# A change to a kernel

A Trainium2 kernel in raw Bass for eight cores. Each change is traced through the code before it is run; then its result is given, and at the end why.

## The inputs

The reference program's inputs, by name, type and shape, before any split over the cores:

~~~text
x: float32 [16, 256, 128]
ctx_512: float32 [16, 1601, 64]
g_xattn: float32 [1]
g_ffn: float32 [1]
L0_xattn_Wk: float32 [128, 128]
L0_xattn_bk: float32 [128]
L0_xattn_Wq: float32 [128, 128]
L0_xattn_bq: float32 [128]
L0_xattn_Wv: float32 [128, 128]
L0_xattn_bv: float32 [128]
L0_xattn_Wck: float32 [64, 128]
L0_xattn_bck: float32 [128]
L0_xattn_Wcq: float32 [128, 128]
L0_xattn_bcq: float32 [128]
L0_xattn_Wcv: float32 [64, 128]
L0_xattn_bcv: float32 [128]
L0_xattn_Wp: float32 [128, 128]
L0_xattn_bp: float32 [128]
L0_ffn_rw1: float32 [128, 512]
L0_ffn_rb1: float32 [512]
L0_ffn_rw2: float32 [512, 8]
L0_ffn_rb2: float32 [8]
L0_ffn_w1: float32 [8, 128, 512]
L0_ffn_b1: float32 [8, 512]
L0_ffn_w2: float32 [8, 512, 128]
L0_ffn_b2: float32 [8, 128]
~~~

## The kernel

This version passes the check below. Parts that the changes do not touch are left out, as marked.

~~~python
from contextlib import ExitStack
import concourse.bass as bass
from concourse import mybir
from concourse.alu_op_type import AluOpType as ALU
F32 = mybir.dt.float32
F32R = mybir.dt.float32r
BF16 = mybir.dt.bfloat16
U32 = mybir.dt.uint32
ACT = mybir.ActivationFunctionType
AX_X = mybir.AxisListType.X
CORES = 8
P = 128
T = 256
C = 128
H = 16
D = C // H
GROUP = 4
GROUPS = H // GROUP
HEAD_ROWS = 4 * D
SHIFT, SHIFT_STEP = 3, 16
VW = D + 1
PAIR = 2
EPS = 1e-5
NEG = -1.0e37
DMA = 16
LEAD = 3
EARLY = 9
WARM_UP = 24
CROSS, SELF = 0, 1
def join_stats(nc, dve, stats, joined, mean, var_eps, joined_1, joined_2, eps_done, count):
    nc.vector.tensor_tensor(joined[:, :, 0:2], stats[:, :, 1:3], stats[:, :, 4:6], ALU.add)
    nc.vector.tensor_tensor(joined[:, :, 2], stats[:, :, 1], stats[:, :, 4], ALU.subtract).then_inc(joined_1, 1)
    dve.wait_ge(joined_1, count)
    nc.vector.tensor_scalar(mean, joined[:, :, 0], 0.5, None, ALU.mult)
    nc.vector.tensor_scalar(joined[:, :, 3], joined[:, :, 1], 1.0 / C, EPS, ALU.mult, ALU.add)
    nc.vector.scalar_tensor_tensor(joined[:, :, 4], joined[:, :, 2], 0.25, joined[:, :, 2], ALU.mult,
                                   ALU.mult).then_inc(joined_2, 1)
    dve.wait_ge(joined_2, count)
    nc.vector.tensor_tensor(var_eps, joined[:, :, 3], joined[:, :, 4], ALU.add).then_inc(eps_done, 1)
def layer(nc, x, ctx_t, w, k_rows, gate_rows, out):
    B = x.shape[0]
    CK, TC = ctx_t.shape[1:]
    NCH = -(-TC // P)
    TAIL = TC - (NCH - 1) * P
    KEYS = T + TC
    KW = T + NCH * P
    STEPS = (NCH - 1) // PAIR + 2
    assert (NCH - 1) % PAIR == 0
    NG = B * GROUPS
    ALL = NG * STEPS
    QUARTERS = 4
    QW = TC // QUARTERS
    LAST_W = TC - (QUARTERS - 1) * QW
    LAST_W += LAST_W % 2
    assert QW % 2 == 0 and LAST_W <= 512
    SCALE = float(D) ** -0.5
    BANKS = 3
    SUB = B * T // P
    E, HID = w["ffn_w"].shape[0], w["rw1"].shape[1]
    M, NE = HID // P, E + 1
    HALVED = 2
    WIDE_FROM = GROUP * (ALL - 10)
    SMALL_BANK = BANKS + 1
    def score_bank(number):
        if number >= WIDE_FROM:
            return (number - WIDE_FROM) % (BANKS + 1)
        s, k = divmod(number, GROUP)
        if k < BANKS:
            return k
        done, d = divmod(s - 1, STEPS)
        small = d in (1, STEPS - LEAD) or (done, d) in ((GROUPS, 2), (GROUPS, 3), (GROUPS + 1, 3), (GROUPS + 1, 4))
        return 0 if small else SMALL_BANK
    def bank_before(number):
        before = number - 1
        while score_bank(before) != score_bank(number):
            before -= 1
        return before
    def hidden_no(e, m, b):
        return b * HALVED * M + e * M + m if e < HALVED else B * HALVED * M + (e - HALVED) * M + m
    def parts_no(e, m, b):
        return b * M + m if e == 1 else B * M + (e - HALVED) * M + m
    UNITS = [("cross", qt, i, kc) for i in range(GROUP) for qt in range(2) for kc in range(QUARTERS)]
    UNITS += [("self", qt, i, 0) for qt in range(2) for i in (0, 2)]
    NU = len(UNITS)
    HEAD_UNITS = 2 * QUARTERS
    UNITS_AHEAD = [5, 3, 4, 5, 4, 5, 5, 5]
    assert len(UNITS_AHEAD) == STEPS and sum(UNITS_AHEAD) == NU
    QSLOTS = 3
    def ahead(s):
        n, pos = divmod(s + LEAD, STEPS)
        if n == 0:
            first, last = (EARLY + (NU - EARLY) * t // (STEPS - LEAD) for t in (s, s + 1))
        else:
            first, last = sum(UNITS_AHEAD[:pos]), sum(UNITS_AHEAD[:pos + 1])
        return n + 1, list(range(first, last))
    with ExitStack() as ctx:
        def sb(name, shape, dt=F32):
            return ctx.enter_context(nc.sbuf_tensor(name, shape, dt))
        def psum(name, shape):
            return ctx.enter_context(nc.psum_tensor(name, shape, F32))
        def sem(name):
            return ctx.enter_context(nc.semaphore(name))
# ... lines 103 to 112 left out
        up_hi, up_lo = sb("up_hi", [P, NE, HID], F32R), sb("up_lo", [P, NE, HID], F32R)
        down_hi, down_lo = sb("down_hi", [P, E, M, C], F32R), sb("down_lo", [P, E, M, C], F32R)
        fb = sb("fb", [P, w["fb"].shape[1]])
        up_b = fb[:, 0:NE * M].rearrange("p (e m) -> p e m", m=M)
        rw2_sb = fb[:, NE * M:NE * M + M * E].rearrange("p (m e) -> p m e", e=E)
        rb2_row, ffn_gate_in = fb[:, NE * M + M * E:NE * M + M * E + E], fb[:, NE * M + M * E + E:NE * M + M * E + E + 1]
        b2_cols = fb[:, NE * M + M * E + E + 1:NE * M + M * E + E + 1 + E]
        ffn_gate, expert_no = sb("ffn_gate", [P, 1]), sb("expert_no", [P, E])
        x_in, xn, xn_t = sb("x_in", [P, SUB, C]), sb("xn", [P, SUB, C]), sb("xn_t", [P, B * T])
# ... lines 122 to 124 left out
        LAST_ROWS = slice(CK - 1, P)
# ... lines 126 to 129 left out
        KEY_PARTS, QUERY_PARTS = (0, 0, 1), (0, 1, 0)
# ... lines 131 to 144 left out
        ps_y = psum("ps_y", [P, 2, T])
        ps_m = psum("ps_m", [P, 512])
        k_flat = k_parts[:, :, :].rearrange("p a n -> p (a n)")
        kx_flat = kx[:, :, :].rearrange("p g n -> p (g n)")
        q_flat = [t[:, :, :, :].rearrange("p i s n -> p (i s n)") for t in q]
        v_flat = [t[:, :, :, :].rearrange("p c h d -> p (c h d)") for t in v]
        probs_flat = probs[:, :, :, :].rearrange("p a i n -> p (a i n)")
        q_parts_flat = q_parts[:, :, :, :, :].rearrange("p b a s n -> p (b a s n)")
        later_k = probs_flat[:, 0:2 * KEYS].rearrange("p (a n) -> p a n", a=2)
        later_q = xn[:, 0:2, :].rearrange("p t c -> p (t c)")
        TR, HW = B * T, M * B * T
        def carve(flat, *widths):
            edges = [sum(widths[:k]) for k in range(len(widths) + 1)]
            assert edges[-1] <= flat.shape[1]
            return [flat[:, a:b] for a, b in zip(edges, edges[1:])]
        def by_m(flat):
            return flat.rearrange("p (m t) -> p m t", t=TR)
        assert (NG - 1) % QSLOTS == 1
        hid_router, acc, rows_n, y = carve(k_flat, HW, TR, TR, TR)
        hid = [by_m(hid_router), by_m(probs_flat[:, 0:HW])]
        hid_hi = [by_m(q_flat[n][:, 0:HW]) for n in (0, 2)]
        x_hi, x_lo = carve(q_parts_flat, TR, TR)
        hid_lo_0, hid_lo_1 = carve(kx_flat[:, 0:(GROUPS - 1) * KW], HW, HW)
        hid_lo = [by_m(hid_lo_0), by_m(hid_lo_1)]
        weighed, gates_t = carve(v_flat[0], 2 * TR, TR)
        weighed, gates_t = weighed.rearrange("p (a n) -> p a n", n=TR), gates_t[0:E, :]
        spread = [t.rearrange("p (e n) -> p e n", n=TR) for t in
                  carve(q_flat[(NG - 1) % QSLOTS].bitcast(F32), 2 * TR, 2 * TR) + carve(probs_flat[:, HW:2 * HW], 2 * TR, 2 * TR)]
        rows_n, y = (t.rearrange("p (t c) -> p t c", c=C) for t in (rows_n, y))
        logits, best, best_at, best_no, diff, half_tanh, prob, pick, gates = carve(
            xn_t[:, :], SUB * E, SUB * 8, SUB * 8, SUB * 2, SUB, SUB, 2 * SUB, 2 * SUB * E, SUB * E)
        logits, best, best_at, best_no, gates = (
            t.rearrange("p (t e) -> p t e", t=SUB) for t in (logits, best, best_at.bitcast(U32), best_no, gates))
        prob = prob.rearrange("p (k t) -> p k t", k=2)
        pick = pick.rearrange("p (k t e) -> p k t e", k=2, t=SUB)
        RING_H, RING_O = BANKS, BANKS + 1
        ps_h, ps_o = ps_a, ps_s
        ps_t = ps_y[:, :, :].rearrange("p s t -> p (s t)")
        out_banks = [ps_o[:, n, :] for n in range(BANKS)] + [ps_m[:, :]]
        last_banks = [ps_o[:, 0, :], ps_o[:, 1, :]]
        score_banks = [ps_s[:, n, :] for n in range(BANKS)] + [ps_a[:, 0, :], ps_m[:, :]]
        wc_in, wa_in, wb_in, x_loaded = sem("wc_in"), sem("wa_in"), sem("wb_in"), sem("x_loaded")
        ctx_loaded = [sem(f"ctx{b}_loaded") for b in range(B)]
        idents_zero, idents_set, mask_set = sem("idents_zero"), sem("idents_set"), sem("mask_set")
        half_set, head_mask_set, ones_set, pads_set, v_ones_set = (
            sem("half_set"), sem("head_mask_set"), sem("ones_set"), sem("pads_set"), sem("v_ones_set"))
        y_zeroed, rows_zeroed = sem("y_zeroed"), sem("rows_zeroed")
        gate_set, bp_gated_set, x_plus_set = sem("gate_set"), sem("bp_gated_set"), sem("x_plus_set")
        stats_done, joined_1, joined_2, eps_done = sem("stats_done"), sem("joined_1"), sem("joined_2"), sem("eps_done")
        rstd_done, xn_done, xnt_ps, xnt_done = sem("rstd_done"), sem("xn_done"), sem("xnt_ps"), sem("xnt_done")
        qk_ps, qk_hi, qk_lo = sem("qk_ps"), sem("qk_hi"), sem("qk_lo")
        cq_ps, cq_hi, cq_lo = sem("cq_ps"), sem("cq_hi"), sem("cq_lo")
        ck_ps, ck_hi, ck_lo = sem("ck_ps"), sem("ck_hi"), sem("ck_lo")
        cv_ps, cv_done, v_ps, v_done = sem("cv_ps"), sem("cv_done"), sem("v_ps"), sem("v_done")
        kx_in = [sem(f"kx{g}_in") for g in range(GROUPS)]
        q_rows_zeroed, shift_zeroed = sem("q_rows_zeroed"), sem("shift_zeroed")
        cross_rows_in, own_rows_in, rows_in = sem("cross_rows_in"), sem("own_rows_in"), sem("rows_in")
        first_spread, spread_done = sem("first_spread"), sem("spread_done")
        later_hi, later_lo, later_k_stored = sem("later_hi"), sem("later_lo"), sem("later_k_stored")
        first_own_in = sem("first_own_in")
        unit_ready, unit_reduced = sem("unit_ready"), sem("unit_reduced")
        neg_done, shift_hi, shift_lo = sem("neg_done"), sem("shift_hi"), sem("shift_lo")
        shift_ps, shift_t_done, shift_in = sem("shift_ps"), sem("shift_t_done"), sem("shift_in")
        scores_ready, exp_done, pv_done = sem("scores_ready"), sem("exp_done"), sem("pv_done")
        probs_masked = sem("probs_masked")
        y_copied, y_turned, y_rec_done, y_scaled, y_added = (
            sem("y_copied"), sem("y_turned"), sem("y_rec_done"), sem("y_scaled"), sem("y_added"))
        yt_ps, yt_done, out_ps = sem("yt_ps"), sem("yt_done"), sem("out_ps")
        w_loaded = sem("w_loaded")
        w_hi, w_split = sem("w_hi"), sem("w_split")
        x1_done = sem("x1_done")
        fb_in = sem("fb_in")
        rows_stats_done, rows_eps_done = sem("rows_stats_done"), sem("rows_eps_done")
        rows_joined_1, rows_joined_2 = sem("rows_joined_1"), sem("rows_joined_2")
        rows_rstd_done, rows_n_done, turned = sem("rows_rstd_done"), sem("rows_n_done"), sem("turned")
        small_set = sem("small_set")
        ffn_gate_set = sem("ffn_gate_set")
        x_hi_done, x_lo_done = sem("x_hi_done"), sem("x_lo_done")
        up_ready = sem("up_ready")
        silu_done, hid_hi_done, hid_lo_done = sem("silu_done"), sem("hid_hi_done"), sem("hid_lo_done")
        logits_ps, logits_done = sem("logits_ps"), sem("logits_done")
        best_done, at_done, diff_done = sem("best_done"), sem("at_done"), sem("diff_done")
        tanh_done, prob_done, pick_done = sem("tanh_done"), sem("prob_done"), sem("pick_done")
        picked, gates_done = sem("picked"), sem("gates_done")
        gates_ps, gates_t_done = sem("gates_ps"), sem("gates_t_done")
        gates_stored, spread_in = sem("gates_stored"), [sem(f"spread{j}_in") for j in range(E // 2)]
        down_ready, weighed_done, added = sem("down_ready"), sem("weighed_done"), sem("added")
        ffn_out_ps, y_done = sem("ffn_out_ps"), sem("y_done")
        last_weighed, sum_ps, sum_added = sem("last_weighed"), sem("sum_ps"), sem("sum_added")
        y_stored = sem("y_stored")
        NCK = -(-TC // 512)
        NCV = -(-NCH // 4)
        LATER_COLS = [slice(0, T)] + [slice(T + n * 512, T + min((n + 1) * 512, TC)) for n in range(NCK)]
        LATER_AT = [2, 8, 11, 14, 16]
        assert len(LATER_AT) == len(LATER_COLS)
        CV_BANK = NCV + len(LATER_COLS)
        WEIGHED_AT = [(5, 1), (5, 3), (6, 1), (6, 3), (7, 2), (8, 0)]
        CV_AT = list(range(18, 30))
        ROUTER_STEPS = [ALL - 5, ALL - 4]
        block = ctx.enter_context(nc.Block())
        @block.sync
        def _(sp):
            def load_later_keys(g):
                rows = slice(g * GROUP * D, (g + 1) * GROUP * D)
                for a, part in enumerate(KEY_PARTS):
                    sp.dma_start(kx[a:P:4, g, 0:KEYS].bitcast(F32), k_rows[rows, part, :]).then_inc(kx_in[g], DMA)
            def load_keys(g, cols, done):
                rows = slice(g * GROUP * D, (g + 1) * GROUP * D)
                for a, part in enumerate(KEY_PARTS):
                    if done is kx_in[0] and a == 2 and cols.start == T:
                        sp.wait_ge(ck_lo, NCK)
                    if a == 0:
                        sp.wait_ge(ones_set, g + 1)
                    sp.dma_start(kx[a:P:4, g, cols].bitcast(F32), k_parts[rows, part, cols]).then_inc(done, DMA)
            def load_query_rows(n, kinds, done):
                b, g = divmod(n, GROUPS)
                rows = slice(g * GROUP * D, (g + 1) * GROUP * D)
                for a, part in enumerate(QUERY_PARTS):
                    sp.dma_start(q_rows[a:P:4, kinds, :].bitcast(F32), q_parts[rows, b, part, kinds, :].bitcast(F32)).then_inc(done, DMA)
            def load_queries(n):
                sp.wait_ge(spread_done, n)
                if n == 1:
                    sp.wait_ge(first_spread, GROUP)
                if n == GROUPS:
                    sp.wait_ge(later_lo, 1)
                load_query_rows(n, slice(0, 2), rows_in)
            def store_shift(n):
                sp.wait_ge(shift_t_done, n + 1)
                dst = q[n % QSLOTS][SHIFT:P:SHIFT_STEP, :, :, :].bitcast(F32).rearrange("p i s n -> p (i s n)")
                sp.dma_start(dst, shift_t[:, :].bitcast(F32)).then_inc(shift_in, DMA)
            def load_weights(e):
                if e == 0:
                    sp.wait_ge(ck_ps, B * NCK)
                    sp.wait_ge(cv_ps, B * NCV)
                else:
                    sp.wait_ge(w_split, e)
                src = w["rw1"] if e == 0 else w["ffn_w"][e - 1]
                sp.dma_start(w_raw[:, 0:src.shape[1]], src).then_inc(w_loaded, DMA)
# ... lines 283 to 291 left out
            sp.wait_ge(cq_lo, 1)
            load_query_rows(0, slice(CROSS, CROSS + 1), cross_rows_in)
            sp.wait_ge(ck_hi, NCK)
            load_keys(0, slice(T, KEYS), kx_in[0])
            for b in range(1, B):
                sp.wait_ge(cv_ps, NCV)
                sp.dma_start(ctx_in[0:CK, :], ctx_t[b]).then_inc(ctx_loaded[b], DMA)
            sp.wait_ge(qk_lo, 1)
            load_query_rows(0, slice(SELF, SELF + 1), own_rows_in)
            load_keys(0, slice(0, T), first_own_in)
            load_keys(1, slice(0, KEYS), kx_in[1])
            load_queries(1)
            for n, cols in enumerate(LATER_COLS):
# ... lines 305 to 307 left out
            for g in range(2, GROUPS):
                load_keys(g, slice(0, KEYS), kx_in[g])
            load_queries(2)
            load_weights(0)
# ... lines 312 to 335 left out
        def _(pe):
            read_by = {}
            def after_read(bank, reader, count):
                if bank in read_by:
                    pe.wait_ge(*read_by[bank])
                read_by[bank] = (reader, count)
# ... lines 342 to 368 left out
            def unit(n, u):
# ... lines 370 to 393 left out
                else:
                    own = slice(qt * P, (qt + 1) * P)
                    both = out.rearrange("p (h n) -> p h n", n=T)
                    pe.matmul(both[:, :, own], ident_b[:, :], mask_q[:, :].unsqueeze(1).broadcast_to([P, 2, P]),
                              start=True, stop=False, skip_group_check=True)
                    for h in range(2):
                        mm = pe.matmul(both[:, h, 0:(qt + 1) * P], q_n[:, i + h, SELF, own], kx[:, g, 0:(qt + 1) * P],
                                       start=False, stop=(h == 1), skip_group_check=True)
                mm.then_inc(unit_ready, 1)
            def pv(s):
# ... lines 404 to 418 left out
                for c in range(PAIR if d < STEPS - 1 else 1):
                    t = PAIR * d + c
                    for i in range(GROUP):
# ... lines 422 to 426 left out
                        elif t == NCH:
                            mm = pe.matmul(y_i[:, SELF, :], v_i, p_i[:, T:2 * T], start=True, stop=False)
                        else:
                            mm = pe.matmul(y_i[:, SELF, P:T], v_i, p_i[:, 0:P], start=False, stop=True)
                mm.then_inc(pv_done, 1)
            def shift_job(n):
                pe.wait_ge(shift_lo, n + 1)
                after_read("m", shift_t_done, n + 1)
                pe.transpose(ps_m[:, 0:P], shift[:, 0:P].bitcast(F32),
                             ident[:, :]).then_inc(shift_ps, 1)
            def turn_y(n):
                pe.wait_ge(y_copied, n + 1)
                after_read("m", y_scaled, n + 1)
                for st in range(2):
                    for t in range(2):
                        at = (2 * st + t) * P
                        mm = pe.transpose(ps_m[:, at:at + P], y_raw[:, st, t * P:(t + 1) * P], ident[:, :])
                mm.then_inc(y_turned, 1)
            def turn_heads(b):
                pe.wait_ge(y_added, GROUPS * (b + 1))
                after_read("m", x1_done, b + 1)
                for t in range(2):
                    mm = pe.transpose(ps_m[:, t * P:(t + 1) * P], y_tok[:, b, t, :], ident[:, :])
                mm.then_inc(yt_ps, 1)
            def project(b):
                pe.wait_ge(yt_done, b + 1)
                for t in range(2):
                    mm = pe.matmul(ps_m[:, T + t * C:T + (t + 1) * C], y_t[:, t * P:(t + 1) * P], wp, start=True, stop=True)
                mm.then_inc(out_ps, 1)
            def ck_job(b, n, name, bank):
                after_read(name, *((ck_lo, n + 1) if b == 0 else (later_hi, n + 2)))
                k0, k1 = n * 512, min((n + 1) * 512, TC)
                pe.matmul(bank[:, 0:k1 - k0], wc[:, 0:C], ctx_in[:, k0:k1], start=True, stop=True).then_inc(ck_ps, 1)
            def cv_chunk(b, ch, name, bank):
                n, at = divmod(ch, 4)
                if at == 0:
                    after_read(name, cv_done, b * NCV + n + 1)
                keys = P if ch < NCH - 1 else TAIL
                mm = pe.matmul(bank[0:keys, at * C:(at + 1) * C], ctx_in[:, ch * P:ch * P + keys],
                               wc[:, C:2 * C], start=True, stop=True)
                if at == 3 or ch == NCH - 1:
                    mm.then_inc(cv_ps, 1)
            def qk_job(b, name, bank):
                after_read(name, *((qk_lo, 1) if b == 0 else (later_hi, 1)))
                tokens = xn_t[:, b * T:(b + 1) * T]
                pe.matmul(bank[:, 0:T], wq, tokens, start=True, stop=True)
                pe.matmul(bank[:, T:2 * T], wk, tokens, start=True, stop=True).then_inc(qk_ps, 1)
            def turn_rows(b):
                pe.wait_ge(rows_n_done, b + 1)
                after_read("m", x_lo_done, b + 1)
                for t in range(2):
                    mm = pe.transpose(ps_m[:, t * P:(t + 1) * P], rows_n[:, 2 * b + t, :], ident[:, :])
                mm.then_inc(turned, 1)
            def up(e, m, b=0):
# ... lines 481 to 489 left out
                if b == 0 and m == 0:
                    pe.wait_ge(w_split, e + 1)
                cols = slice(m * P, (m + 1) * P)
                rows = slice(b * T, (b + 1) * T) if e < HALVED else slice(0, TR)
                bank = ps_h[:, (n + 1) % RING_H, 0:rows.stop - rows.start]
                pe.matmul(bank, up_hi[:, e, cols], x_hi[:, rows], start=True, stop=False)
                pe.matmul(bank, up_lo[:, e, cols], x_hi[:, rows], start=False, stop=False)
                if e < HALVED and m == 0:
                    pe.wait_ge(x_lo_done, b + 1)
                pe.matmul(bank, up_hi[:, e, cols], x_lo[:, rows], start=False, stop=True).then_inc(up_ready, 1)
            def router_down(b, t):
                if b == 0 and t == 0:
                    pe.wait_ge(fb_in, DMA)
                    pe.wait_ge(y_copied, NG)
                if t == 0:
                    pe.wait_ge(silu_done, hidden_no(0, M - 1, b) + 1)
                t += 2 * b
                for m in range(M):
                    mm = pe.matmul(ps_t[:, t * E:(t + 1) * E], hid[0][:, m, t * P:(t + 1) * P],
                                   rw2_sb[:, m, :], start=(m == 0), stop=(m == M - 1))
                if t % 2 == 1:
                    mm.then_inc(logits_ps, 1)
            def down(e, m, b=0):
                pe.wait_ge(hid_hi_done, parts_no(e, m, b) + 1)
                if m == 0:
                    if e > RING_O:
                        pe.wait_ge(weighed_done, e - RING_O)
                    elif e == 1:
                        pe.wait_ge(exp_done, GROUP * ALL)
                rows = slice(b * T, (b + 1) * T) if e < HALVED else slice(0, TR)
                bank, hs = out_banks[(e - 1) % RING_O][:, rows], e % 2
                pe.matmul(bank, down_hi[:, e - 1, m, :], hid_hi[hs][:, m, rows], start=(m == 0), stop=False)
                pe.matmul(bank, down_lo[:, e - 1, m, :], hid_hi[hs][:, m, rows], start=False, stop=False)
                pe.wait_ge(hid_lo_done, parts_no(e, m, b) + 1)
                mm = pe.matmul(bank, down_hi[:, e - 1, m, :], hid_lo[hs][:, m, rows], start=False, stop=(m == M - 1))
                if m == M - 1 and (e >= HALVED or b == B - 1):
                    mm.then_inc(down_ready, 1)
            def transpose_gates():
                pe.wait_ge(gates_done, 1)
                for t in range(SUB):
                    mm = pe.transpose(ps_t[0:E, t * P:(t + 1) * P], gates[:, t, :], ident[:, :])
                mm.then_inc(gates_ps, 1)
            def turn_sum():
                pe.wait_ge(added, E - 2)
                for t in range(SUB):
                    rows = slice(t * P, (t + 1) * P)
                    mm = pe.transpose(ps_t[:, rows], acc[:, rows], ident[:, :])
                mm.then_inc(sum_ps, 1)
            def turn_last():
                pe.wait_ge(weighed_done, E - 1)
                for b in range(B):
                    pe.wait_ge(last_weighed, b + 1)
                    for t in range(2 * b, 2 * b + 2):
                        rows = slice(t * P, (t + 1) * P)
                        mm = pe.transpose(last_banks[b][:, (t - 2 * b) * P:(t - 2 * b + 1) * P], weighed[:, E % 2, rows], ident[:, :])
                    mm.then_inc(ffn_out_ps, 1)
            s_bank = [(("s", n), ps_s[:, n, :]) for n in range(BANKS)]
            a_bank = [(("a", n), ps_a[:, n, :]) for n in range(BANKS)]
            pe.wait_ge(idents_zero, 3)
            for _ in range(WARM_UP):
                pe.matmul(ps_m[:, :], mask_q[:, :], mask_q[:, :].unsqueeze(1).broadcast_to([P, 4, P]), start=True, stop=True)
            pe.wait_ge(idents_set, 2)
            pe.wait_ge(xn_done, 1)
            after_read("m", xnt_done, 1)
            for t in range(SUB):
                mm = pe.transpose(ps_m[:, t * P:(t + 1) * P], xn[:, t, :], ident[:, :])
            mm.then_inc(xnt_ps, 1)
            pe.wait_ge(xnt_done, 1)
            pe.wait_ge(wa_in, DMA)
            after_read(a_bank[1][0], cq_lo, 1)
            pe.matmul(a_bank[1][1], wcq, xn_t[:, :], start=True, stop=True).then_inc(cq_ps, 1)
            pe.wait_ge(wc_in, DMA)
# ... lines 562 to 569 left out
            for t in range(SUB):
                mm = pe.matmul(ps_m[:, t * C:(t + 1) * C], xn_t[:, t * P:(t + 1) * P], wv, start=True, stop=True)
            mm.then_inc(v_ps, 1)
            for u in range(NU):
# ... lines 574 to 614 left out
                if s in ROUTER_STEPS:
                    up(0, ROUTER_STEPS.index(s))
                pv(s)
            up(0, RING_H - 1)
            turn_y(NG - 1)
            up(0, RING_H)
            up(1, 0)
            turn_heads(B - 1)
            up(1, 1)
            project(B - 1)
            up(1, 2)
            up(1, 3)
            router_down(0, 0)
            router_down(0, 1)
            down(1, 0)
            down(1, 1)
            turn_rows(1)
            down(1, 2)
            down(1, 3)
            for e in range(HALVED):
                for m in range(M):
                    up(e, m, 1)
            for t in range(2):
                router_down(1, t)
            for e in range(HALVED, NE):
                for m in range(M):
                    if e < E:
                        up(e, m)
                    elif m < M - 1:
                        for n in (0, 1) if m == 0 else (m + 1,):
                            up(e, n)
                    if e == 3 and m == 2:
                        transpose_gates()
                    down(e - 1, m, B - 1 if e == HALVED else 0)
            for m in range(M):
                down(E, m)
            turn_sum()
            turn_last()
        @block.scalar
        def _(act):
            def exp(s, k):
                number, i, d = GROUP * s + k, k, s % STEPS
                if k == 0 and s >= 2:
                    act.wait_ge(pv_done, s - 1)
                act.wait_ge(scores_ready, number + 1)
                n = PAIR * T if d < STEPS - 1 else P
                act.activation(probs[:, s % 2, i, 0:n], score_banks[score_bank(number)][:, 0:n], ACT.Exp, scale=SCALE).then_inc(exp_done, 1)
            def copy_y(n):
                act.wait_ge(pv_done, STEPS * (n + 1))
                if n >= 1:
                    act.wait_ge(y_turned, n)
                act.activation(y_raw[:, :, :], ps_y[:, :, :], ACT.Copy).then_inc(y_copied, 1)
            def copy_heads(b):
                act.wait_ge(yt_ps, b + 1)
                if b > 0:
                    act.wait_ge(out_ps, b)
                act.activation(y_t[:, :], ps_m[:, 0:T], ACT.Copy).then_inc(yt_done, 1)
            def shift_rows(n):
                act.wait_ge(shift_ps, n + 1)
                if n > 0:
                    act.wait_ge(shift_in, n * DMA)
                act.activation(shift_t[:, :], ps_m[:, 0:P], ACT.Copy).then_inc(shift_t_done, 1)
            def ck(n, bank):
                act.wait_ge(ck_ps, n + 1)
                k0, k1 = n * 512, min((n + 1) * 512, TC)
                act.activation(k_parts[:, 0, T + k0:T + k1].bitcast(F32R), bank[:, 0:k1 - k0], ACT.Copy).then_inc(ck_hi, 1)
            def cv(b, n, bank):
                act.wait_ge(cv_ps, b * NCV + n + 1)
                full = min(4 * n + 4, NCH - 1) - 4 * n
                a = None
                if full > 0:
                    a = act.activation(v[b][:, 4 * n:4 * n + full, :, 0:D],
                                       bank[:, 0:full * C].rearrange("p (a h d) -> p a h d", h=H, d=D), ACT.Copy)
                if 4 * n + 4 >= NCH:
                    a = act.activation(v[b][0:TAIL, NCH - 1, :, 0:D],
                                       bank[0:TAIL, full * C:(full + 1) * C].rearrange("p (h d) -> p h d", d=D), ACT.Copy)
                a.then_inc(cv_done, 1)
            def later_qk(bank):
                act.wait_ge(qk_ps, 2)
                act.activation(later_q, bank[:, 0:T], ACT.Identity, bias=bias[:, 0:1])
                act.activation(q_parts[:, 1, 0, SELF, :], bank[:, 0:T], ACT.Identity, bias=bias[:, 0:1])
                act.activation(later_k[:, 1, 0:T], bank[:, T:2 * T], ACT.Identity, bias=bias[:, 1:2])
                act.activation(later_k[:, 0, 0:T].bitcast(F32R), bank[:, T:2 * T], ACT.Identity, bias=bias[:, 1:2]
                               ).then_inc(later_hi, 1)
            def later_ck(n, bank):
                act.wait_ge(ck_ps, NCK + n)
                cols = LATER_COLS[n]
                act.activation(later_k[:, 1, cols], bank[:, 0:cols.stop - cols.start], ACT.Copy)
                act.activation(later_k[:, 0, cols].bitcast(F32R), bank[:, 0:cols.stop - cols.start], ACT.Copy).then_inc(later_hi, 1)
            def qk(bank):
                act.wait_ge(qk_ps, 1)
                act.activation(q_parts[:, 0, 0, SELF, :], bank[:, 0:T], ACT.Identity, bias=bias[:, 0:1])
                act.activation(k_parts[:, 0, 0:T].bitcast(F32R), bank[:, T:2 * T], ACT.Identity, bias=bias[:, 1:2]).then_inc(qk_hi, 1)
            def rows_hi(b):
                act.wait_ge(turned, b + 1)
                act.activation(x_hi[:, b * T:(b + 1) * T], ps_m[:, 0:T], ACT.Copy).then_inc(x_hi_done, 1)
            def rows_of(e, b):
                return slice(b * T, (b + 1) * T) if e < HALVED else slice(0, TR)
            def silu(e, m, b=0):
                n, rows = hidden_no(e, m, b), rows_of(e, b)
                act.wait_ge(up_ready, n + 1)
                if m == 0 and e == 2:
                    act.wait_ge(logits_ps, B)
                elif m == 0 and e > 2:
                    act.wait_ge(down_ready, e - 2)
                act.activation(hid[e % 2][:, m, rows], ps_h[:, (n + 1) % RING_H, 0:rows.stop - rows.start],
                               ACT.Silu, bias=up_b[:, e, m:m + 1]).then_inc(silu_done, 1)
            def hidden_hi(e, m, b=0):
                rows = rows_of(e, b)
                act.wait_ge(silu_done, hidden_no(e, m, b) + 1)
                act.activation(hid_hi[e % 2][:, m, rows], hid[e % 2][:, m, rows], ACT.Copy).then_inc(hid_hi_done, 1)
            def copy_gates_t():
                act.wait_ge(gates_ps, 1)
                act.activation(gates_t, ps_t[0:E, :], ACT.Copy).then_inc(gates_t_done, 1)
            s_bank, a_bank = [ps_s[:, n, :] for n in range(BANKS)], [ps_a[:, n, :] for n in range(BANKS)]
            act.wait_ge(xnt_ps, 1)
            act.activation(xn_t[:, :], ps_m[:, :], ACT.Copy).then_inc(xnt_done, 1)
            act.wait_ge(wa_in, DMA)
            act.wait_ge(cq_ps, 1)
# ... lines 734 to 794 left out
        def _(dve):
            def reduce_unit(n, u):
                number = NU * n + u
                dve.wait_ge(unit_ready, number + 1)
                kind, qt, i, kc = UNITS[u]
                src = ps_a[:, number % BANKS, :]
                if kind == "cross":
                    out, src = max_x[:, i, qt, kc:kc + 1], src[:, 0:QW if kc < QUARTERS - 1 else LAST_W]
                else:
                    out, src = max_s[:, i:i + 2, qt], src.rearrange("p (h n) -> p h n", n=T)[:, :, 0:(qt + 1) * P]
                nc.vector.tensor_reduce(out, src, AX_X, ALU.max).then_inc(unit_reduced, 1)
# ... lines 806 to 820 left out
            def scale_y(n):
                b, g = divmod(n, GROUPS)
                dve.wait_ge(y_turned, n + 1)
                turned = ps_m[:, :].rearrange("p (a r) -> p a r", r=32)
                nc.vector.reciprocal(y_rec[:, :], turned[:, :, D]).then_inc(y_rec_done, 1)
                dve.wait_ge(y_rec_done, n + 1)
                nc.vector.tensor_tensor(y_scaled_sb[:, :, :], turned[:, :, 0:D],
                                        y_rec[:, :].unsqueeze(2).broadcast_to([P, 4 * GROUP, D]), ALU.mult).then_inc(y_scaled, 1)
                dve.wait_ge(y_scaled, n + 1)
                halves = y_scaled_sb[:, :, :].rearrange("p (s t i) d -> p s t (i d)", s=2, t=2)
                nc.vector.tensor_tensor(y_tok[:, b, :, g * GROUP * D:(g + 1) * GROUP * D], halves[:, CROSS, :, :],
                                        halves[:, SELF, :, :], ALU.add).then_inc(y_added, 1)
            def residual(b):
                dve.wait_ge(out_ps, b + 1)
                dve.wait_ge(x_plus_set, 1)
                nc.vector.scalar_tensor_tensor(x_new[:, 2 * b:2 * b + 2, :], ps_m[:, T:2 * T].rearrange("p (t c) -> p t c", c=C),
                                               gate[:, 0:1], x_in[:, 2 * b:2 * b + 2, :], ALU.mult, ALU.add
                                               ).then_inc(x1_done, 1)
            def norm_rows(b):
                tiles = slice(2 * b, 2 * b + 2)
                dve.wait_ge(x1_done, b + 1)
                for t in range(2 * b, 2 * b + 2):
                    a = nc.vector.bn_stats(stats[:, t, :], x_new[:, t, :])
                a.then_inc(rows_stats_done, 1)
                dve.wait_ge(rows_stats_done, b + 1)
                join_stats(nc, dve, stats[:, tiles, :], joined[:, tiles, :], mean[:, tiles], var_eps[:, tiles],
                           rows_joined_1, rows_joined_2, rows_eps_done, b + 1)
            def scale_rows(b):
                dve.wait_ge(rows_rstd_done, b + 1)
                for g in range(GROUPS):
                    dve.wait_ge(kx_in[g], 3 * DMA)
                for t in range(2 * b, 2 * b + 2):
                    a = nc.vector.tensor_scalar(rows_n[:, t, :], x_new[:, t, :], mean[:, t:t + 1], rstd[:, t:t + 1],
                                                ALU.subtract, ALU.mult)
                a.then_inc(rows_n_done, 1)
            def rows_lo(b):
                dve.wait_ge(x_hi_done, b + 1)
                cols = slice(b * T, (b + 1) * T)
                nc.vector.tensor_tensor(x_lo[:, cols], ps_m[:, 0:T], x_hi[:, cols].bitcast(F32), ALU.subtract
                                        ).then_inc(x_lo_done, 1)
            def hidden_lo(e, m, b=0):
                rows = slice(b * T, (b + 1) * T) if e < HALVED else slice(0, TR)
                dve.wait_ge(hid_hi_done, parts_no(e, m, b) + 1)
                hs = e % 2
                nc.vector.tensor_tensor(hid_lo[hs][:, m, rows], hid[hs][:, m, rows], hid_hi[hs][:, m, rows].bitcast(F32),
                                        ALU.subtract).then_inc(hid_lo_done, 1)
            def weigh_expert(e):
                dve.wait_ge(down_ready, e)
                dve.wait_ge(spread_in[(e - 1) // 2], DMA)
                if e > 3:
                    dve.wait_ge(added, e - 3)
                nc.vector.scalar_tensor_tensor(acc if e == 1 else weighed[:, e % 2, :], out_banks[(e - 1) % RING_O],
                                               b2_cols[:, e - 1:e], spread[(e - 1) // 2][:, (e - 1) % 2, :], ALU.add, ALU.mult
                                               ).then_inc(weighed_done, 1)
            def weigh_last(b):
                rows = slice(b * T, (b + 1) * T)
                dve.wait_ge(down_ready, E)
                dve.wait_ge(spread_in[(E - 1) // 2], DMA)
                dve.wait_ge(added, E - 3)
                nc.vector.scalar_tensor_tensor(weighed[:, E % 2, rows], out_banks[(E - 1) % RING_O][:, rows], b2_cols[:, E - 1:E],
                                               spread[(E - 1) // 2][:, (E - 1) % 2, rows], ALU.add, ALU.mult).then_inc(last_weighed, 1)
            def best_two():
                dve.wait_ge(logits_ps, B)
                nc.vector.tensor_tensor(logits[:, :, :], ps_t[:, 0:SUB * E].rearrange("p (t e) -> p t e", e=E),
                                        rb2_row.rearrange("p (a e) -> p a e", a=1).broadcast_to([P, SUB, E]),
                                        ALU.add).then_inc(logits_done, 1)
                dve.wait_ge(small_set, 1)
                dve.wait_ge(logits_done, 1)
                for t in range(SUB):
                    a = nc.vector.max(best[:, t, :], logits[:, t, :])
                a.then_inc(best_done, 1)
                dve.wait_ge(best_done, 1)
                nc.vector.tensor_tensor(diff, best[:, :, 0], best[:, :, 1], ALU.subtract).then_inc(diff_done, 1)
                for t in range(SUB):
                    a = nc.vector.max_index(best_at[:, t, :], best[:, t, :], logits[:, t, :])
                a.then_inc(at_done, 1)
            def probabilities():
                dve.wait_ge(at_done, 1)
                nc.vector.tensor_copy(best_no[:, :, :], best_at[:, :, 0:2]).then_inc(pick_done, 1)
                dve.wait_ge(tanh_done, 1)
                nc.vector.tensor_scalar(prob[:, 0, :], half_tanh, 0.5, 0.5, ALU.mult, ALU.add)
                nc.vector.tensor_scalar(prob[:, 1, :], half_tanh, -0.5, 0.5, ALU.mult, ALU.add).then_inc(prob_done, 1)
            def pick_expert(k):
                dve.wait_ge(pick_done, 1)
                dve.wait_ge(prob_done, 1)
                for t in range(SUB):
                    a = nc.vector.tensor_scalar(pick[:, k, t, :], expert_no[:, :], best_no[:, t, k:k + 1],
                                                prob[:, k, t:t + 1], ALU.is_equal, ALU.mult)
                a.then_inc(picked, 1)
            def add_gates():
                dve.wait_ge(picked, 2)
                nc.vector.tensor_tensor(gates[:, :, :], pick[:, 0, :, :], pick[:, 1, :, :], ALU.add).then_inc(gates_done, 1)
            def add_sum():
                dve.wait_ge(sum_ps, 1)
                nc.vector.scalar_tensor_tensor(y, ps_t.rearrange("p (t c) -> p t c", c=C),
                                               ffn_gate[:, 0:1], x_new[:, :, :], ALU.mult, ALU.add).then_inc(sum_added, 1)
            def finish(b):
                tiles = slice(2 * b, 2 * b + 2)
                dve.wait_ge(ffn_out_ps, b + 1)
                dve.wait_ge(sum_added, 1)
                nc.vector.scalar_tensor_tensor(y[:, tiles, :], last_banks[b][:, 0:T].rearrange("p (t c) -> p t c", c=C),
                                               ffn_gate[:, 0:1], y[:, tiles, :], ALU.mult, ALU.add).then_inc(y_done, 1)
            def lo_part(out_lo, hi, src, bias_col):
                return nc.vector.scalar_tensor_tensor(out_lo, src, bias_col, hi, ALU.add, ALU.subtract)
            def ck(n, bank):
                dve.wait_ge(ck_hi, n + 1)
                k0, k1 = n * 512, min((n + 1) * 512, TC)
                nc.vector.tensor_tensor(k_parts[:, 1, T + k0:T + k1].bitcast(F32R), bank[:, 0:k1 - k0],
                                        k_parts[:, 0, T + k0:T + k1], ALU.subtract).then_inc(ck_lo, 1)
            def qk(bank):
                dve.wait_ge(qk_hi, 1)
                lo_part(q_parts[:, 0, 1, SELF, :], q_parts[:, 0, 0, SELF, :].bitcast(F32), bank[:, 0:T], bias[:, 0:1])
                lo_part(k_parts[:, 1, 0:T].bitcast(F32R), k_parts[:, 0, 0:T], bank[:, T:2 * T], bias[:, 1:2]).then_inc(qk_lo, 1)
# ... lines 934 to 959 left out
            for b in range(B):
                a = nc.vector.tensor_tensor(v[b][:, NCH:NCH + 2, :, 0:D],
                                            ps_m[:, b * 2 * C:(b + 1) * 2 * C].rearrange("p (t h d) -> p t h d", h=H, d=D),
                                            bv_row.rearrange("p (a h d) -> p a h d", a=1, d=D).broadcast_to([P, 2, H, D]), ALU.add)
            a.then_inc(v_done, 1)
# ... lines 965 to 985 left out
                if done == GROUPS and d == 3:
                    residual(0)
                if done == GROUPS and d == 5:
                    norm_rows(0)
                if done == GROUPS + 1 and d == 2:
                    scale_rows(0)
                if done == GROUPS + 1 and d == 4:
                    rows_lo(0)
            scale_y(NG - 1)
            residual(B - 1)
            norm_rows(1)
            for m in range(2):
                hidden_lo(1, m)
            scale_rows(1)
            for m in range(2, M):
                hidden_lo(1, m)
            rows_lo(1)
            dve.wait_ge(fb_in, DMA)
            dve.wait_ge(ffn_gate_set, 1)
            for m in range(M - 1):
                hidden_lo(1, m, 1)
            for e in range(HALVED, NE):
                if e == 2:
                    best_two()
                for m in range(M):
                    hidden_lo(*((e, m - 1) if m > 0 else (e - 1, M - 1, B - 1 if e == HALVED else 0)))
                    if e == 2 and m == 0:
                        probabilities()
                    if e == 2 and m in (1, 2):
                        pick_expert(m - 1)
                    if e == 2 and m == 3:
                        add_gates()
                    if (e, m) in WEIGHED_AT:
                        weigh_expert(WEIGHED_AT.index((e, m)) + 1)
                    if e == E and m == M - 2:
                        weigh_expert(E - 1)
            hidden_lo(E, M - 1)
            for b in range(B):
                weigh_last(b)
            add_sum()
            for b in range(B):
                finish(b)
        @block.gpsimd
        def _(pool):
            nc.gpsimd.memset(minus_half[:, :], -0.5).then_inc(half_set, 1)
            for m in (ident, ident_b):
                nc.gpsimd.memset(m[:, :], 0.0).then_inc(idents_zero, 1)
            nc.gpsimd.memset(mask_q[:, :], 0.0).then_inc(idents_zero, 1)
            pool.wait_ge(idents_zero, 3)
            for m in (ident, ident_b):
                nc.gpsimd.affine_select(out=m[:, :], in_=m[:, :], compare_op=ALU.not_equal, fill=1.0, base=0,
                                        pattern=[[-1, P]], channel_multiplier=1).then_inc(idents_set, 1)
            nc.gpsimd.memset(head_mask[:, :], 1.0).then_inc(head_mask_set, 1)
            pool.wait_ge(head_mask_set, 1)
            nc.gpsimd.affine_select(out=head_mask[:, :], in_=head_mask[:, :], compare_op=ALU.is_ge, fill=0.0, base=0,
                                    pattern=[[-HEAD_ROWS, GROUP]], channel_multiplier=1).then_inc(head_mask_set, 1)
            pool.wait_ge(head_mask_set, 2)
            nc.gpsimd.affine_select(out=head_mask[:, :], in_=head_mask[:, :], compare_op=ALU.is_ge, fill=0.0, base=HEAD_ROWS - 1,
                                    pattern=[[HEAD_ROWS, GROUP]], channel_multiplier=-1).then_inc(head_mask_set, 1)
            nc.gpsimd.memset(kx[:, 0, 0:KEYS].bitcast(F32), 1.0).then_inc(ones_set, 1)
            pool.wait_ge(half_set, 1)
            pool.wait_ge(eps_done, 1)
            nc.gpsimd.tensor_tensor(rstd[:, :], var_eps[:, :], minus_half[:, :], ALU.pow).then_inc(rstd_done, 1)
            pool.wait_ge(ck_ps, 1)
            nc.gpsimd.affine_select(out=mask_q[:, :], in_=mask_q[:, :], compare_op=ALU.is_ge, fill=NEG, base=0,
                                    pattern=[[-1, P]], channel_multiplier=1).then_inc(mask_set, 1)
            nc.gpsimd.memset(kx[:, :, KEYS:KW].bitcast(F32), 0.0).then_inc(pads_set, 1)
            for g in range(1, GROUPS):
                nc.gpsimd.memset(kx[:, g, 0:KEYS].bitcast(F32), 1.0).then_inc(ones_set, 1)
            pool.wait_ge(ones_set, GROUPS)
            for b in range(B):
                a = nc.gpsimd.memset(v[b][:, :, :, D:VW], 1.0)
            a.then_inc(v_ones_set, 1)
            pool.wait_ge(wb_in, DMA)
            pool.wait_ge(gate_set, 1)
# ... lines 1061 to 1065 left out
            def spread_queries(n):
                if n == 0:
                    pool.wait_ge(own_rows_in, 3 * DMA)
                else:
                    pool.wait_ge(rows_in, 3 * n * DMA)
                if n >= QSLOTS:
                    pool.wait_ge(scores_ready, GROUP * STEPS * (n - QSLOTS + 1))
                kinds = slice(SELF if n == 0 else CROSS, SELF + 1)
                for i in range(GROUP):
                    a = nc.gpsimd.tensor_scalar(q[n % QSLOTS][:, i, kinds, :], q_rows[:, kinds, :].bitcast(F32),
                                                head_mask[:, i:i + 1], None, ALU.mult)
                a.then_inc(spread_done, 1)
            def mask_probs(n):
                for own in range(2):
                    s = STEPS * n + STEPS - 2 + own
                    pool.wait_ge(exp_done, GROUP * (s + 1))
                    at = T * (1 - own)
                    tile = probs[:, s % 2, :, at:at + P]
                    nc.gpsimd.affine_select(out=tile, in_=tile, compare_op=ALU.is_ge, fill=0.0, base=0,
                                            pattern=[[0, GROUP], [1, P]], channel_multiplier=-1).then_inc(probs_masked, 1)
            def split_weights(e):
# ... lines 1087 to 1090 left out
                if e > 0:
                    a = nc.gpsimd.tensor_copy(down_hi[:, e - 1, :, :], raw_down)
                a.then_inc(w_hi, 1)
                pool.wait_ge(w_hi, e + 1)
                a = nc.gpsimd.tensor_tensor(up_lo[:, e, :], raw_up, up_hi[:, e, :].bitcast(F32), ALU.subtract)
                if e > 0:
                    a = nc.gpsimd.tensor_tensor(down_lo[:, e - 1, :, :], raw_down, down_hi[:, e - 1, :, :].bitcast(F32),
                                                ALU.subtract)
                a.then_inc(w_split, 1)
            def rows_rstd(b):
                pool.wait_ge(rows_eps_done, b + 1)
                tiles = slice(2 * b, 2 * b + 2)
                nc.gpsimd.tensor_tensor(rstd[:, tiles], var_eps[:, tiles], minus_half[:, tiles], ALU.pow).then_inc(rows_rstd_done, 1)
            for e in range(E):
# ... lines 1105 to 1125 left out
            for e in range(2, E):
                pool.wait_ge(weighed_done, e)
                if e > 2:
                    pool.wait_ge(added, e - 2)
                nc.gpsimd.tensor_tensor(acc, acc, weighed[:, e % 2, :], ALU.add).then_inc(added, 1)
def build(nc, a, out):
    B = a["x"].shape[0]
    gate_rows = nc.dram_tensor("gate_rows", [a["ffn_w"].shape[0], B * T], F32, kind="Internal").ap()
    k_rows = nc.dram_tensor("k_rows", [C, 2, T + a["ctx_t"].shape[2]], F32, kind="Internal").ap()
    layer(nc, a["x"], a["ctx_t"], {n: a[n] for n in ("wc", "wa", "wb", "rw1", "ffn_w", "fb")}, k_rows, gate_rows,
          out.rearrange("b t c -> (b t) c"))
def kernel(**inputs):
# ... lines 1138 to 1143 left out
    def rows(v):
        return np.repeat(v.reshape(1, -1), P, 0)
    def by_partition(v):
        return v.reshape(-1, P).T
    E, _, hid = i["w1"].shape
# ... lines 1149 to 1161 left out
    for core in range(CORES):
        mine = slice(core * per_core, (core + 1) * per_core)
        arrays = {"x": x[mine], "ctx_t": ctx_t[mine], **shared}
        in_maps.append({f"in_{n}": np.ascontiguousarray(v) for n, v in arrays.items()})
    nc = bacc.Bacc("TRN2", target_bir_lowering=False, num_devices=CORES)
    aps = {n[3:]: nc.dram_tensor(n, v.shape, _mybir.dt.from_np(v.dtype), kind="ExternalInput").ap()
           for n, v in in_maps[0].items()}
    out = nc.dram_tensor("out", aps["x"].shape, _mybir.dt.from_np(x.dtype), kind="ExternalOutput").ap()
# ... lines 1170 to 1173 left out
~~~

## The check

Each version is built for the chip and then run in the instruction-level simulator with its race detector on. The run must end, and the outputs must be finite and agree with the reference within bounds. A version can fail by a data race, a semaphore race, a deadlock, NaN or inf, wrong values, a read of memory that it has not written, or a refusal by the build. The simulator fills memory that was never written with NaN and refuses most reads of bytes that still belong to an earlier tile. The race detector takes semaphore waits and drains, with what follows from them, as order. Queue order serves between TensorE's matmuls and transposes, except in the row-tile case below; on another engine it does not order a compute instruction's write after an earlier compute instruction's read, whatever the distance. It also counts as data races, when nothing orders them, two engines on one PSUM bank and 32-partition quadrant, reads included; two matmuls from different row tiles of one tiling mode into one bank and quadrant; and two Pool instructions in which different Q7 cores both read or both write the same 16 partitions, the cores being counted from each operand's start partition. A wait on an engine's compute instruction covers its earlier compute instructions. Most reads of SBUF or PSUM bytes last written under another tensor's name are refused, padding included.

## Change 1, to the kernel above

~~~diff
--- before.py
+++ after.py
@@ -181,7 +181,8 @@
         ps_h, ps_o = ps_a, ps_s
         ps_t = ps_y[:, :, :].rearrange("p s t -> p (s t)")
         out_banks = [ps_o[:, n, :] for n in range(BANKS)] + [ps_m[:, :]]
-        last_banks = [ps_o[:, 0, :], ps_o[:, 1, :]]
+        last_out = [ps_m[:, 0:T], ps_o[:, 0, 0:T]]
+        last_banks = [ps_o[:, 1, :], ps_o[:, 2, :]]
         score_banks = [ps_s[:, n, :] for n in range(BANKS)] + [ps_a[:, 0, :], ps_m[:, :]]
         wc_in, wa_in, wb_in, x_loaded = sem("wc_in"), sem("wa_in"), sem("wb_in"), sem("x_loaded")
         ctx_loaded = [sem(f"ctx{b}_loaded") for b in range(B)]
@@ -230,7 +231,7 @@
         gates_stored, spread_in = sem("gates_stored"), [sem(f"spread{j}_in") for j in range(E // 2)]
         down_ready, weighed_done, added = sem("down_ready"), sem("weighed_done"), sem("added")
         ffn_out_ps, y_done = sem("ffn_out_ps"), sem("y_done")
-        last_weighed, sum_ps, sum_added = sem("last_weighed"), sem("sum_ps"), sem("sum_added")
+        last_down, last_weighed, sum_ps, sum_added = sem("last_down"), sem("last_weighed"), sem("sum_ps"), sem("sum_added")
         y_stored = sem("y_stored")
         NCK = -(-TC // 512)
         NCV = -(-NCH // 4)
@@ -524,6 +525,16 @@
                 mm = pe.matmul(bank, down_hi[:, e - 1, m, :], hid_lo[hs][:, m, rows], start=False, stop=(m == M - 1))
                 if m == M - 1 and (e >= HALVED or b == B - 1):
                     mm.then_inc(down_ready, 1)
+            def down_last(b):
+                rows, bank, hs = slice(b * T, (b + 1) * T), last_out[b], E % 2
+                pe.wait_ge(weighed_done, E - RING_O + b)
+                for m in range(M):
+                    pe.wait_ge(hid_hi_done, parts_no(E, m, 0) + 1)
+                    pe.matmul(bank, down_hi[:, E - 1, m, :], hid_hi[hs][:, m, rows], start=(m == 0), stop=False)
+                    pe.matmul(bank, down_lo[:, E - 1, m, :], hid_hi[hs][:, m, rows], start=False, stop=False)
+                    pe.wait_ge(hid_lo_done, parts_no(E, m, 0) + 1)
+                    mm = pe.matmul(bank, down_hi[:, E - 1, m, :], hid_lo[hs][:, m, rows], start=False, stop=(m == M - 1))
+                mm.then_inc(last_down, 1)
             def transpose_gates():
                 pe.wait_ge(gates_done, 1)
                 for t in range(SUB):
@@ -646,8 +657,8 @@
                     if e == 3 and m == 2:
                         transpose_gates()
                     down(e - 1, m, B - 1 if e == HALVED else 0)
-            for m in range(M):
-                down(E, m)
+            for b in range(B):
+                down_last(b)
             turn_sum()
             turn_last()
         @block.scalar
@@ -874,10 +885,10 @@
                                                ).then_inc(weighed_done, 1)
             def weigh_last(b):
                 rows = slice(b * T, (b + 1) * T)
-                dve.wait_ge(down_ready, E)
+                dve.wait_ge(last_down, b + 1)
                 dve.wait_ge(spread_in[(E - 1) // 2], DMA)
                 dve.wait_ge(added, E - 3)
-                nc.vector.scalar_tensor_tensor(weighed[:, E % 2, rows], out_banks[(E - 1) % RING_O][:, rows], b2_cols[:, E - 1:E],
+                nc.vector.scalar_tensor_tensor(weighed[:, E % 2, rows], last_out[b], b2_cols[:, E - 1:E],
                                                spread[(E - 1) // 2][:, (E - 1) % 2, rows], ALU.add, ALU.mult).then_inc(last_weighed, 1)
             def best_two():
                 dve.wait_ge(logits_ps, B)
@@ -1017,12 +1028,11 @@
                         add_gates()
                     if (e, m) in WEIGHED_AT:
                         weigh_expert(WEIGHED_AT.index((e, m)) + 1)
-                    if e == E and m == M - 2:
-                        weigh_expert(E - 1)
             hidden_lo(E, M - 1)
-            for b in range(B):
-                weigh_last(b)
+            weigh_expert(E - 1)
+            weigh_last(0)
             add_sum()
+            weigh_last(1)
             for b in range(B):
                 finish(b)
         @block.gpsimd
~~~

### Trace

1. The hunks in order.
   - `last_banks` moves from `ps_o` banks 0 and 1 to banks 1 and 2. A new list `last_out` names `ps_m[:, 0:T]` and `ps_o[:, 0, 0:T]`.
   - A semaphore `last_down` is added.
   - PE gains `down_last(b)`, which computes the last expert in two token halves into `last_out[b]`.
   - The PE tail replaces `down(E, m)` for all m with `down_last(0)` and `down_last(1)`.
   - DVE `weigh_last(b)` waits on `last_down` in place of `down_ready` at E, and reads `last_out[b]`.
   - The DVE tail moves `weigh_expert(E - 1)` from inside the loop to after `hidden_lo(E, M - 1)`, and puts `add_sum()` between the two `weigh_last` calls.

2. The constants. `WEIGHED_AT` has six entries, giving experts 1 to 6, and `weigh_expert(E - 1)` is the next, so E = 8 and NE = 9. `weighed` carries two slots of TR = B*T columns, and `carve(ps...)` views such as `ps_t` have B*T = 512 columns, so B = 2. `hidden_lo(1, m)` for m in 0..1 then 2..M-1, beside `up(1, 3)` and `down(1, 3)`, gives M = 4. RING_O = 4, and `out_banks` is o0, o1, o2, m. Expert 1 uses o0, 2 uses o1, 3 uses o2, 4 uses m, 5 uses o0, 6 uses o1, 7 uses o2, and expert 8 formerly used m.

3. Does `down_last(0)` overwrite `ps_m` before its last reader has finished? `pe.wait_ge(weighed_done, E - RING_O + b)` is 4 for b = 0. `weighed_done` is raised only by `weigh_expert` on DVE, in order 1, 2, 3 and so on, so 4 means that expert 4's read of `ps_m` is complete. Earlier users of `ps_m`, such as `rows_hi`, `rows_lo` and `residual`, precede expert 4's use, and PE's own writes are earlier in its queue. This read is ordered.

4. Does `down_last(1)` overwrite o0 under a reader? Its wait is weighed_done >= 5. Expert 5, (5-1) % 4 = 0, is the last to use o0 before it. Old `turn_last(0)` also wrote o0, but now writes o1. The wait matches the bank exactly.

5. Accumulation bits. For b = 0, m = 0 the first matmul has `start=(m == 0)` and clears the bits of the whole bank `ps_m` over four quadrants; the PSUM page of the Trainium skill says that this clear takes the full 2 KiB bank, so another open group there would be broken. Only columns 0:256 form a group, and all twelve matmuls of it run before b = 1 begins in a different bank. Expert 4's data in columns 256:512 has been read already. The last matmul at m = 3 has `stop=True`. For b = 1 the same holds in o0. No group is interleaved.

6. Operands of `down_last`. `hs` = 8 % 2 = 0; `hid_hi[0][:, m, rows]` is [128, 256]; the output is [128, 256] fp32, half a bank. `parts_no(8, m, 0)` = 2*4 + 6*4 + m = 32 + m, so m = 0 waits for 33 and m = 3 for 36. Both `hid_hi_done` and `hid_lo_done` reach 36, since expert 1 gives 8 and experts 2 to 8 give 28. Each half reads after the full-width hidden tile is written, because for e >= HALVED `hidden_hi` and `hidden_lo` cover `slice(0, TR)`. The counts fit.

7. `down_ready` now stops at 7: expert 1 once, at b = B-1, and experts 2 to 7 once each. Printed waiters are `silu`, at most e-2 = 6, and `weigh_expert(7)`, needing 7. The changed `weigh_last` no longer asks for 8. Parts of the SP, ACT and Pool blocks are left out, so a waiter there cannot be checked.

8. Does moving `weigh_expert(7)` later starve anything? Between the old and new place DVE runs `hidden_lo(8, 2)` and `hidden_lo(8, 3)`. They need `hid_hi_done` 35 and 36, from `silu(8, m)`, from `up(8, 3)` issued by PE at e = 8, m = 2. Before that PE has `down(7, 0)` and `down(7, 1)`, which need hidden parts of expert 7 and weighed_done >= 3 only. `silu(8, 0)` needs down_ready 6. None needs weighed_done 7. Part of `up` is left out, but its printed ring use concerns `ps_h`. No cycle appears.

9. The tail, by hand. DVE `weigh_expert(7)` needs down_ready 7, `spread_in[3]` and added >= 4. Pool's e = 5 gives added 4, having needed weighed_done 5. `weigh_last(0)` needs last_down 1 and added >= 5, which Pool gives at e = 6. PE reaches last_down 1 with weighed_done 4 and the hidden parts, then last_down 2 with weighed_done 5. `turn_sum` needs added 6, that is Pool's e = 7 and weighed_done 7, which DVE raised before `weigh_last(0)`. `add_sum` then gets sum_ps 1.

10. Could `add_sum` before `weigh_last(1)` lock against `turn_last`? PE issues `turn_sum` ahead of `turn_last`, and `turn_sum` asks for nothing from `weigh_last`. `turn_last` b = 0 needs last_weighed 1, already raised; b = 1 needs last_weighed 2, which DVE raises after `add_sum`, whose input is done. The chain ends.

11. Bank sharing in the tail.
    - `weigh_expert(7)` reads o2 while PE writes m or o0.
    - `weigh_last(0)` reads m while PE may write o0 or ps_y.
    - `add_sum` reads ps_y while PE may write o1.
    - `weigh_last(1)` reads o0 while PE may write o1; had `last_banks[0]` still been o0 this would collide.
    - `finish(0)` reads o1 while PE writes o2.
    
    PE's first write to o1 follows weighed_done 7, which covers expert 6's read. Its write to o2 follows the same wait, covering expert 7's read of o2.

12. SBUF hazards. `weighed` slot 0 was expert 6's; Pool's read of it is covered by added >= 5 in `weigh_last`. Slot 1 for expert 7 was expert 5's, covered by added >= 4. `turn_last` reads slot 0 rows of half b after last_weighed b+1. `add_sum` writes all of `y`, a separate piece of `k_flat`, and `finish` waits for sum_added 1. `turn_sum` writes ps_t after added 6, which follows the gates' copy through `spread_in`, so moving it against `weigh_last` changes nothing.

13. Is every last_down wait met by one source? Only PE increments it, in queue order, and nothing clears it. One added semaphore keeps the named list below the 256 on the core, of which some are reserved. The new `weigh_last` input is one PSUM tensor of [128, 256], fp32, beside an SBUF tensor and a [P, 1] scalar, which is legal for VectorE.

14. Weighing: no fault follows from the printed lines. The riskiest new access is the transpose into `last_banks[1]` = o2 beside expert 7's late read of that bank; `pe.wait_ge(weighed_done, E - 1)` closes it. The remaining doubt is an unprinted waiter on `down_ready`. The forecast is that the check will be passed.

Verdict before the run: it passes the check (chance of passing: 94 in 100).

### Result

The version passed the check.

## Why change 1 passed

A near version failed with a data race:

~~~text
PsumBankConflict: PSUM bank conflict (core 0): DVE READ(ps_m) and the earlier PE WRITE(ps_m) both use PSUM bank 7, partitions 0-31, and nothing orders them: the earlier instruction is PE instruction #1707 and engine DVE is only synchronized with PE instructions through #1695.
Prior Instruction I-2778 :  PE Matmult wait:S[hid_lo_done]>=36 out=[dt.float32@ps_m_set+256:[[512, 128], [1, 256]]] in=[dt.float32r@kx_set+1792:[[7680, 128], [1, 256]], dt.float32r@down_hi_set+3968:[[4096, 128], [1, 128]]] start_tensor_calc=False stop_tensor_calc=True tile_size=(128, 128) tile_position=(0, 0)  update:S[last_down]++1
[cut]
~~~

From that version to this one:

~~~diff
--- before.py
+++ after.py
@@ -182,5 +182,6 @@
         ps_t = ps_y[:, :, :].rearrange("p s t -> p (s t)")
         out_banks = [ps_o[:, n, :] for n in range(BANKS)] + [ps_m[:, :]]
-        last_banks = [ps_o[:, 0, :], ps_o[:, 1, :]]
+        last_out = [ps_m[:, 0:T], ps_o[:, 0, 0:T]]
+        last_banks = [ps_o[:, 1, :], ps_o[:, 2, :]]
         score_banks = [ps_s[:, n, :] for n in range(BANKS)] + [ps_a[:, 0, :], ps_m[:, :]]
         wc_in, wa_in, wb_in, x_loaded = sem("wc_in"), sem("wa_in"), sem("wb_in"), sem("x_loaded")
@@ -526,12 +527,12 @@
                     mm.then_inc(down_ready, 1)
             def down_last(b):
-                rows, bank, hs = slice(b * T, (b + 1) * T), out_banks[(E - 1) % RING_O], E % 2
-                pe.wait_ge(weighed_done, E - RING_O)
+                rows, bank, hs = slice(b * T, (b + 1) * T), last_out[b], E % 2
+                pe.wait_ge(weighed_done, E - RING_O + b)
                 for m in range(M):
                     pe.wait_ge(hid_hi_done, parts_no(E, m, 0) + 1)
-                    pe.matmul(bank[:, rows], down_hi[:, E - 1, m, :], hid_hi[hs][:, m, rows], start=(m == 0), stop=False)
-                    pe.matmul(bank[:, rows], down_lo[:, E - 1, m, :], hid_hi[hs][:, m, rows], start=False, stop=False)
+                    pe.matmul(bank, down_hi[:, E - 1, m, :], hid_hi[hs][:, m, rows], start=(m == 0), stop=False)
+                    pe.matmul(bank, down_lo[:, E - 1, m, :], hid_hi[hs][:, m, rows], start=False, stop=False)
                     pe.wait_ge(hid_lo_done, parts_no(E, m, 0) + 1)
-                    mm = pe.matmul(bank[:, rows], down_hi[:, E - 1, m, :], hid_lo[hs][:, m, rows], start=False, stop=(m == M - 1))
+                    mm = pe.matmul(bank, down_hi[:, E - 1, m, :], hid_lo[hs][:, m, rows], start=False, stop=(m == M - 1))
                 mm.then_inc(last_down, 1)
             def transpose_gates():
@@ -888,5 +889,5 @@
                 dve.wait_ge(spread_in[(E - 1) // 2], DMA)
                 dve.wait_ge(added, E - 3)
-                nc.vector.scalar_tensor_tensor(weighed[:, E % 2, rows], out_banks[(E - 1) % RING_O][:, rows], b2_cols[:, E - 1:E],
+                nc.vector.scalar_tensor_tensor(weighed[:, E % 2, rows], last_out[b], b2_cols[:, E - 1:E],
                                                spread[(E - 1) // 2][:, (E - 1) % 2, rows], ALU.add, ALU.mult).then_inc(last_weighed, 1)
             def best_two():
~~~

The change makes DVE read half 0 of expert 8 while PE still computes half 1. `weigh_last(0)` waits for `last_down` 1, raised by the last of `down_last(0)`'s twelve matmuls, and nothing makes PE hold `down_last(1)` until that read is over.

The line that keeps this right is `last_out = [ps_m[:, 0:T], ps_o[:, 0, 0:T]]`: half 1 goes to another bank.

The near version put both halves in `out_banks[(E - 1) % RING_O]`, which is `ps_m`, at disjoint columns. Its message shows the PE write at `ps_m_set+256`, the last matmul of half 1 (`update:S[last_down]++1`), against a DVE read of bank 7. DVE is synchronized through #1695 and the write is #1707: 12 instructions later, one half's matmuls. The reader is therefore likely `weigh_last(0)`; the message does not print it. The rule, in the check and on the PSUM page, counts bank and quadrant, not columns.

The move is complete because the wait `E - RING_O + b` gives 5 for half 1, covering expert 5's read of `ps_o` bank 0. `last_banks` also leaves that bank, so `turn_last`'s first transposes do not meet `weigh_last(1)`. Before the change, `down_ready` at E released DVE only after all of expert 8's matmuls.

On a chip. No chip run of this version is shown, and a pass in the simulator leaves that open.

The trace in hindsight. Step 11 decided it: "`weigh_last(0)` reads m while PE may write o0 or ps_y" names separate banks for exactly the overlap that failed in the near version. Step 4 gives the wait of 5 for half 1.

Step 2 is false in "`carve(ps...)` views such as `ps_t`": `ps_t` is `ps_y[:, :, :].rearrange("p s t -> p (s t)")`, with 2*T = 512 columns. The sizes hold: the message's `hid_lo_done` of 36 and offset 3968 = 7*512 + 3*128 agree with E = 8 and M = 4.

Steps 7 and 8 left open an unseen `down_ready` waiter and the unprinted part of `up`; the pass shows that neither blocks the run. Step 12 leans on left-out code for the gates' copy.

To carry over. When a matmul result is split so that another engine reads one half while TensorE computes the next, check that the halves lie in different PSUM banks or 32-partition quadrants, and that the new bank's earlier reader and later writer are both ordered; disjoint columns of one bank and quadrant do not suffice.
